# A change to a kernel

A Trainium2 kernel in raw Bass. Each change is traced through the code before it is run; then its result is given, and at the end why.

## The inputs

From the reference program:

~~~python
kernel_name = 'mk_seq_postln_d1_jaxref_r4_fa05a4'
~~~

The reference program's inputs, by name, type and shape:

~~~text
L0_attn_x: float32 [8, 1024, 256]
L0_attn_Wq: float32 [256, 256]
L0_attn_bq: float32 [256]
L0_attn_Wk: float32 [256, 256]
L0_attn_bk: float32 [256]
L0_attn_Wv: float32 [256, 256]
L0_attn_bv: float32 [256]
L0_attn_Wo: float32 [256, 256]
L0_attn_bo: float32 [256]
L0_ffn_router_w0: float32 [256, 32]
L0_ffn_wg0: float32 [32, 256, 128]
L0_ffn_wu0: float32 [32, 256, 128]
L0_ffn_wd0: float32 [32, 128, 256]
L0_ffn_router_w1: float32 [256, 32]
L0_ffn_wg1: float32 [32, 256, 128]
L0_ffn_wu1: float32 [32, 256, 128]
L0_ffn_wd1: float32 [32, 128, 256]
~~~

## The kernel

This version passes the check below. Parts that the changes do not touch are left out, as marked.

~~~python
import numpy as np
import math
import concourse.bass as bass
from concourse import mybir
from contextlib import ExitStack
F32, BF16, I32, U32 = mybir.dt.float32, mybir.dt.bfloat16, mybir.dt.int32, mybir.dt.uint32
F32R = mybir.dt.float32r
ALU, ACT, AX = mybir.AluOpType, mybir.ActivationFunctionType, mybir.AxisListType
P = 128
L, D, H, DH = 1024, 256, 16, 16
DC = D // P
G = 4
HALF = 512
KC = L // P
UPB = H // G
STEPS = (L // HALF) * KC
SPB = UPB * STEPS
# ... lines 18 to 32 left out
EPS = 1e-5
NE, HID, NG, TOPK = 32, 128, 2, 2
RSQRT_SEED = 0x5F3759DF
def n_tiles(tokens):
# ... lines 37 to 42 stand in the diff
    at, out = 0, {}
    for name, width in (("ident", P), ("iota", max(n_tiles(nb * L), nb * NE)), ("scan", KC), ("pid", 1), ("spots", TOPK)):
        out[name] = (at, width)
        at += width
# ... lines 47 to 55 left out
def schedule(nb):
    b_jobs, a_jobs = {}, {}
    put = lambda jobs, t, *job: jobs.setdefault(t, []).append(job)
# ... lines 59 to 62 left out
        for c, at in enumerate((start - 56, start - 24)):
# ... lines 64 to 70 left out
        at = chain_at(nb, b)
# ... lines 72 to 82 left out
        at = dict(O=22, norm=23, scale=38, T=48, L=50, x1=48, top2=55, exp=67, route=68, choose=69, marks=72, R=75, ranks=76,
                  rank_sums=77, choices=81)
        rate = 1
    else:
        at = dict(O=22, norm=23, scale=38, T=40, L=41, x1=40, top2=43, exp=45, route=46, choose=46, marks=47, R=48, ranks=49,
                  rank_sums=50, choices=52, table=53, E=55)
# ... lines 89 to 97 left out
ROW = D + 1
NSET = 5
SPILL = 3 * P
LISTS = NG * TOPK
QUARTERS = 4
QUARTER = L // QUARTERS
HEADS, LONE_HEADS = (0, 2, 1, 3), (0, 1, 2, 3)
MAX_STEPS, NORM_STEPS, TOP_STEPS, ROUTE_STEPS, RANK_STEPS = 2, 2 * KC + 13, 2 * KC * NG + 2, 8, 11
# ... lines 106 to 117 stand in the diff
    return nb * L - 2 * P
def region(nb):
    return P + home(nb)
# ... lines 121 to 124 left out
def program(nc, nb, dram, cols, width):
    b_jobs, a_jobs = schedule(nb)
    n_steps = SPB * nb
    first = min(b_jobs)
    steps_end = n_steps + PV_LAG
    n_units = UPB * nb
    n_blank = NG * NE // BLANK
    heads_of = lambda t: HEADS if t + LEAD < n_steps else LONE_HEADS
# ... lines 133 to 138 left out
    for t in range(first, steps_end):
        if 0 <= t < n_steps:
            for j in heads_of(t):
                b_no[("S", t, j)] = nb_all
# ... lines 143 to 146 left out
        if 0 <= t + LEAD < n_steps:
# ... lines 148 to 152 left out
        if t + LEAD == n_steps - 1:
            b_lone, a_lone = nb_all, na_all
    with ExitStack() as ctx:
        ps = lambda name, shape: ctx.enter_context(nc.psum_tensor(name, shape, F32))
        sem = lambda name: ctx.enter_context(nc.semaphore(name))
        class Region:
            def __init__(self, at, end):
                self.at, self.end = at, end
            def tensor(self, name, shape, dt=F32):
                t = nc.alloc_sbuf_tensor_at(name + "_sb", shape, dt, offset=self.at)
                self.at += -(-math.prod(shape[1:]) * (2 if dt == BF16 else 4) // 32) * 32
                assert self.at <= self.end, (name, self.at, self.end)
                return t
        kept = Region(SBUF_FROM, SBUF_TO)
        sb = kept.tensor
        keep = {
            "rank": sb("rank", [P, TOPK, NG, 2 * KC]),
            "expert": sb("expert", [P, TOPK, NG, 2 * KC]),
            "listed": sb("listed", [P, TOPK, NG, 2 * KC], I32),
            "weight": sb("weight", [P, TOPK, NG, nb * KC]),
            "spill": sb("spill", [P, NG, NE]),
            "counts": sb("counts", [P, nb + 1, NG, NE]),
            "consts": sb("consts", [P, width]),
            "place": sb("place", [P, TOPK, nb * KC], I32),
        }
        early_row = sb("early_row", [2, P], I32)
        WGU, WD, WE = NE * DC * 2 * HID, D, NE // WCHUNK
# ... lines 180 to 182 left out
        w0 = Region(w0_at, w1_at)
        sb = w0.tensor
        x_t = sb("x_t", [P, DC, L])
        w_q, w_k, w_v = (sb(n, [P, DC, D]) for n in ("w_q", "w_k", "w_v"))
# ... lines 187 to 193 left out
        w_o = sb("w_o", [P, DC, D])
# ... lines 195 to 199 left out
        w1 = Region(w1_at, t_at)
        sb = w1.tensor
        q_stack[1], k_stack[1] = sb("q_stack1", [P, PAIRS_U, L]), sb("k_stack1", [P, PAIRS_U, L])
        o_feat_at = w1.at
        o_feat[1] = sb("o_feat1", [P, DC, L])
        o_den = sb("o_den", [P, DC, L])
        y = sb("y", [P, KC, D])
        v_sb[1] = sb("v_sb1", [P, KC * H * VW + DH])
        logits = sb("logits", [P, KC * NG, NE])
        shifted = sb("shifted", [P, KC * NG * NE + KC * NG])
        top_val = sb("top_val", [P, KC * NG, 8])
        top_idx = sb("top_idx", [P, KC * NG, 8], U32)
        hot = [sb(f"hot{i}", [P, NG, KC, NE], BF16) for i in range(TOPK)]
        totals_at = w1.at
        totals, incl = (sb(n, [P, NG * NE * KC]) for n in ("totals", "incl"))
        den = sb("den", [P, H * L // P])
        denom = sb("denom", [P, KC * NG])
        stats, mean_var = sb("stats", [P, KC, 6]), sb("mean_var", [P, KC, 2])
        rstd, half_var, newton, shift = (sb(n, [P, KC]) for n in ("rstd", "half_var", "newton", "shift"))
        spilling = sb("spilling", [P, NG])
        tri_bf, ones_bf = (sb(n, [P, P], BF16) for n in ("tri_bf", "ones_bf"))
# ... lines 221 to 225 left out
        attn = Region(t_at, SBUF_TO)
        sb = attn.tensor
        x_rows = [sb(f"x_rows{i}", [P, ROW]) for i in range(2)]
        tiles_at = attn.at
        probs = [sb(f"probs{i}", [P, G, HALF]) for i in range(NPR)]
        o_raw = sb("o_raw", [P, 2, HALF])
        stage = [sb(f"stage{i}", [P, TOPK, ROW]) for i in range(2)]
        bo_row = sb("bo_row", [P, D])
        blank_row = sb("blank", [P, ROW])
        bias = sb("bias", [P, 3, DC])
        listed = keep["listed"]
# ... lines 237 to 240 left out
        x1_of = lambda b: x1_cols(parts[0][:, :, :].rearrange("p n l -> p (n l)") if b < nb - 2 else v_sb[b % 2][:, 0:KC * D])
        first_k_swapped = y[:, 0:L // D, :].rearrange("p t d -> p (t d)")
        swapped_of = lambda b, c, which: first_k_swapped if (b, c, which) == (0, 0, 1) else swapped_tile[:, :]
        ps_a = [ps(f"ps_a{i}", [P, 2, HALF]) for i in range(NAR)]
        ps_b = [ps(f"ps_b{i}", [P, HALF]) for i in range(NBR)]
        ps_o = ps("ps_o", [P, HALF])
# ... lines 247 to 268 left out
        s_pool, s_mask = sem("pool_step"), sem("upper_parts_made")
# ... lines 270 to 278 left out
        s_list = [sem(f"rows_listed{i}") for i in range(2)]
        s_table, s_owner = sem("table_step"), sem("owners_made")
        consts = keep["consts"]
# ... lines 282 to 285 left out
        pool_no = {}
        k_step = lambda b, c: SPB * b + (-48, -16)[c]
        pool_order = []
        for b in range(nb):
            for c in range(DC):
                pool_order.append((k_step(b, c), "split", (b, c)))
            pool_order.append((SPB * b + (57 if b < nb - 1 else SPB), "bias_y", (b,)))
            if b < nb - 1:
                pool_order.append((SPB * (b + 1) + 8, "norm_o", (b,)))
                pool_order.append((chain_at(nb, b)["choose"], "choose", (b,)))
                pool_order.append((chain_at(nb, b)["rank_sums"], "rank_sums", (b,)))
# ... lines 297 to 305 left out
        listed_before = lambda b, t: 16 * (LISTS * (b * KC // 2 + (t // 2 if b < nb - 2 else 0)) + (TOPK * (t // 2) if b == nb - 2 else 0))
# ... lines 307 to 313 left out
        def rotate(eng, b, c, which):
# ... lines 315 to 319 left out
            eng.tensor_tensor(f[:, :], f[:, :], trig[:, 0, :], ALU.mult).then_inc(s_pool, 1)
            eng.tensor_tensor(swapped, swapped, trig[:, 1, :], ALU.mult).then_inc(s_pool, 1)
            eng.wait_ge(s_pool, at + 2)
            eng.tensor_tensor(f[:, :], f[:, :], swapped, ALU.add).then_inc(s_pool, 1)
        def lower(eng, b, c, which):
# ... lines 325 to 330 left out
            eng.tensor_tensor(parts[which][:, 1, :], feat[which][:, :], parts[which][:, 0, :],
                              ALU.subtract).then_inc(s_pool, 1)
        def upper(vec, b, c, which):
            n = b * DC + c
            vec.wait_ge(s_pool, pool_no[("split", (b, c))] + 3 * (which + 1))
# ... lines 336 to 343 left out
        def norm_o(eng, b):
# ... lines 345 to 347 left out
            for c in range(DC):
                o = o_feat[b % 2][:, c, :]
                eng.tensor_tensor(o, o, o_den[:, c, :], ALU.mult).then_inc(s_pool, 1)
                eng.wait_ge(s_pool, at + 2 * c + 1)
                eng.tensor_scalar(o, o, bias[:, 2, c:c + 1], None, ALU.add).then_inc(s_pool, 1)
        def choose(pool, b):
# ... lines 354 to 361 left out
            pool.tensor_scalar(keep["weight"][:, 0, :, tile], by(denom[:, :]), 0.5, None, ALU.mult).then_inc(s_route, 1)
            for kk in range(TOPK):
                pool.tensor_copy(keep["expert"][:, kk, :, half], by(top_idx[:, :, kk])).then_inc(s_route, 1)
            pool.wait_ge(s_route, at + 5)
            pool.tensor_tensor(keep["weight"][:, 1, :, tile], by(exps[:, n * NE:]),
                               keep["weight"][:, 0, :, tile], ALU.mult).then_inc(s_route, 1)
        def rank_sums(pool, b):
# ... lines 369 to 375 left out
            pool.tensor_tensor(get(totals[:, :]), get(totals[:, :]),
                              keep["counts"][:, b, :, :].unsqueeze(3).to_broadcast([P, NG, NE, KC]), ALU.add).then_inc(s_rank, 1)
            pool.wait_ge(s_rank, at + 4)
            pool.tensor_tensor(keep["counts"][:, b + 1, :, :], keep["counts"][:, b, :, :],
                              get(incl[:, :])[:, :, :, KC - 1], ALU.add).then_inc(s_rank, 1)
# ... lines 381 to 397 left out
        def spread_inverse(eng, b, heads):
            if b:
                eng.wait_ge(s_pool, norm_o_done(b - 1))
# ... lines 401 to 417 left out
        def attention_sync(sp):
# ... lines 419 to 425 left out
            def swap(b, c, which):
                sp.wait_ge(s_bdrain, b_no[("QK"[which], b, c, QUARTERS - 1)] + 1)
                if which == 1 and (b, c) != (0, 0):
                    sp.wait_ge(s_pool, pool_no[("split", (b, c))] + 3)
                elif (b, c) != (0, 0):
                    sp.wait_ge(s_pool, split_done(b * DC + c - 1))
# ... lines 432 to 434 left out
            def parts_out(b, c, which):
                sp.wait_ge(s_pool, pool_no[("split", (b, c))] + 7 + which)
# ... lines 437 to 439 left out
            def first_stack():
                first_part(sp, 1, 0)
                sp.wait_ge(s_pool, SPLIT_STEPS)
                first_part(sp, 1, 1)
            def stack(u):
# ... lines 445 to 447 left out
                if u >= NSTK:
                    sp.wait_ge(s_bfill, b_no[("S", STEPS * (u - NSTK + 1) - 1, heads_of(STEPS * (u - NSTK + 1) - 1)[-1])] + 1)
# ... lines 450 to 491 left out
            def residual(b):
# ... lines 493 to 495 left out
                else:
                    sp.wait_ge(s_pool, SPLIT_STEPS)
# ... lines 498 to 502 left out
            def stage_in(b, t):
                m = b * KC + t
                sp.wait_ge(s_x1, 16 * (b + 1))
                if m >= 2:
                    sp.wait_ge(s_list[t % 2], listed_before(b, t))
                sp.dma_start(stage[t % 2][:, :, 0:D], dram["x1"][m * P:(m + 1) * P, :].unsqueeze(1).to_broadcast([P, TOPK, D])
                             ).then_inc(s_stage[t % 2], 16)
            def first_gate_up(c):
                sp.wait_ge(s_bfill, b_no[("V", nb - 1, KC - 1)] + 1)
                sp.wait_ge(s_pool, split_done(nb * DC - 1))
                sp.wait_ge(s_parts, 16 * 2 * nb * DC)
                if c >= 6:
                    sp.wait_ge(s_bfill, b_no[("S", STEPS * (n_units - 2) - 1, heads_of(STEPS * (n_units - 2) - 1)[-1])] + 1)
                load_gate_up(sp, 0, c)
            def first_down(c):
                if c < 4:
                    sp.wait_ge(s_bfill, b_no[("S", STEPS * (n_units - 1) - 1, heads_of(STEPS * (n_units - 1) - 1)[-1])] + 1)
                elif c < 6:
# ... lines 521 to 524 left out
            def first_rows():
                for n in range(2):
                    load_rows(sp, n)
            turns = []
            for i in range(n_blank):
                turns.append(((i + 1) * (n_steps - 8) / (n_blank + 1) + 0.5, 9, blank, (i,)))
            for b in range(nb):
                for c in range(DC):
                    t = k_step(b, c)
                    turns.append((t + 1, 0, swap, (b, c, 0)))
                    turns.append((t + 3, 0, swap, (b, c, 1)))
                    turns.append((t + 13, 0, parts_out, (b, c, 0)))
                    turns.append((t + 14, 0, parts_out, (b, c, 1)))
                    for g in (2 * c, 2 * c + 1):
                        u = UPB * b + g
                        if u:
                            turns.append((max(t + 15, STEPS * (u - 2) + 1), 1, stack, (u,)))
                        else:
                            turns.append((t + 12, 0, first_stack, ()))
                turns.append((SPB * b + 54, 4, residual, (b,)))
                if b + 1 < nb:
                    turns.append((SPB * (b + 1) + 3, 4, den_in, (b,)))
                    turns.append((SPB * (b + 1) + 6, 4, den_out, (b,)))
                    turns.append((chain_at(nb, b)["x1"], 5, x1_out, (b,)))
                    turns.append((SPB * b + 3, 6, next_x, (b + 1,)))
                    for t in range(KC):
                        at, rate = list_at(nb, b, t)
                        turns.append((at - 1.5 * LISTS / rate, 7, stage_in, (b, t)))
            for u in range(n_units):
                turns.append((STEPS * u - 3, 2, max_row, (u,)))
                if u + 1 < n_units:
                    turns.append((STEPS * (u + 1) + 2, 3, o_out, (sp, u)))
            start = SPB * (nb - 1)
            for c, at in enumerate((5, 8, 11, 14, 17, 20, 33, 35)):
# ... lines 559 to 565 stand in the diff
        def attention_gpsimd(pool):
            for i in range(NSTK):
                for n, lo in enumerate((SIDE // 2, SIDE + SIDE // 2)):
                    pool.memset(k_stack[i][lo:lo + SIDE // 2, :, :], -1.0).then_inc(s_ones, 1)
# ... lines 570 to 579 left out
            for _, name, args in pool_order:
                if name == "split" and args == (0, 0):
                    pool.wait_ge(s_pool, SPLIT_STEPS)
                elif name == "split":
# ... lines 584 to 587 left out
                elif name == "bias_y":
                    b, = args
                    pool.wait_ge(s_y, FIRST_Y + 16 * (b + 1))
                    pool.tensor_tensor(y[:, :, :], y[:, :, :], bo_row[:, :].unsqueeze(1).to_broadcast([P, KC, D]),
                                       ALU.add).then_inc(s_pool, 1)
                elif name == "norm_o":
                    norm_o(pool, *args)
                elif name == "choose":
                    choose(pool, *args)
                elif name == "rank_sums":
                    rank_sums(pool, *args)
                elif name == "list":
# ... lines 600 to 606 left out
                    pool.tensor_copy(rows[:, :, D:ROW].bitcast(I32), keep["place"][:, :, m:m + 1]).then_inc(s_marked, 1)
                    pool.wait_ge(s_marked, m + 1)
                    step, rate = list_at(nb, b, t)
                    for n, (g, kk) in enumerate((g, kk) for g in range(NG if b < nb - 2 else 1) for kk in range(TOPK)):
                        pool.wait_ge(s_pv, min(step - 1 + n // rate, n_steps))
                        scatter_rows(pool, rows[:, kk, :], g, kk, listed[:, kk, g, at:at + 1], dram).then_inc(s_list[t % 2], 16)
        def attention_scalar(act):
            filled = [0]
            def first_stack():
                first_part(act, 0, 0)
                act.wait_ge(s_pool, SPLIT_STEPS - 1)
# ... lines 618 to 622 left out
            def features(which, b, c, q):
                src = arrived()
                if q == 0 and (b, c) != (0, 0):
                    act.wait_ge(s_pool, split_done(b * DC + c - 1))
                act.activation(feat[which][:, q * QUARTER:(q + 1) * QUARTER], src[:, 0:QUARTER], ACT.Identity,
                               bias=bias[:, which, c:c + 1]).then_inc(s_bdrain, 1)
            def values(b, i):
# ... lines 630 to 632 left out
                act.activation(v_sb[b % 2][:, i * H * VW:(i + 1) * H * VW].rearrange("p (h d) -> p h d", d=VW)[:, :, 0:DH],
                               src[:, 0:D].rearrange("p (h d) -> p h d", d=DH), ACT.Copy).then_inc(s_bdrain, 1)
# ... lines 635 to 647 left out
            for t in range(first, steps_end):
                if t == k_step(0, 0) + 1:
                    first_stack()
                for k in range(2):
                    if 0 <= t < n_steps:
                        for j in heads_of(t)[2 * k:2 * k + 2]:
# ... lines 654 to 656 left out
                            act.activation(probs[t % NPR][:, j, :], src[:, :], ACT.Exp,
                                           scale=float(DH) ** -0.5).then_inc(s_bdrain, 1)
# ... lines 659 to 685 left out
        def attention_tensor(pe):
# ... lines 687 to 735 left out
            def project_out(b, i):
                out = a_tile()
                pe.wait_ge(s_pool, norm_o_done(b))
# ... lines 739 to 783 left out
            def pv(t):
# ... lines 785 to 787 left out
                pe.wait_ge(s_bdrain, b_no[("S", t, heads_of(t)[-1])] + 1)
# ... lines 789 to 830 left out
        def attention_vector(vec):
# ... lines 832 to 836 left out
            def add_heads(b, i):
                src = arrived()
                vec.wait_ge(s_pool, pool_no[("bias_y", (b,))] + 1)
                vec.tensor_tensor(y[:, i, :], src[:, 0, 0:D], y[:, i, :], ALU.add).then_inc(s_adrain, 1)
# ... lines 841 to 901 left out
            def route(b):
# ... lines 903 to 905 left out
                vec.tensor_reduce(denom[:, :], exps[:, 0:n * NE].rearrange("p (a e) -> p a e", e=NE), AX.X, ALU.add).then_inc(s_route, 1)
# ... lines 907 to 929 left out
            def ranks_of_choices(b):
# ... lines 931 to 935 left out
                vec.tensor_reduce(keep["rank"][:, 0, :, half], ii, AX.X, ALU.add).then_inc(s_rank, 1)
                yield 6
                vec.tensor_reduce(keep["rank"][:, 1, :, half], rr, AX.X, ALU.add).then_inc(s_rank, 1)
                yield 6
                vec.wait_ge(s_rank, at + 10)
                if b >= 2:
                    for i in range(2):
                        vec.wait_ge(s_list[i], 16 * LISTS * KC // 2 * (b - 1))
                vec.scalar_tensor_tensor(listed[:, :, :, half], keep["expert"][:, :, :, half], float(region(nb)),
                                         keep["rank"][:, :, :, half], ALU.mult, ALU.add).then_inc(s_rank, 1)
# ... lines 946 to 956 left out
            chores.append((chain_at(nb, nb - 2)["table"], 7, early_table()))
            def between(t):
                room = 4 if 0 <= t + LEAD < n_steps else 1 << 30
# ... lines 960 to 970 left out
            vec.memset(keep["counts"][:, 0, :, :], float(P)).then_inc(s_set, 1)
            for kk in range(TOPK):
                vec.tensor_scalar(keep["place"][:, kk, :], con("iota")[:, 0:nb * KC], float(TOPK * P), con("spots")[:, kk:kk + 1],
# ... lines 974 to 983 left out
            for t in range(first, steps_end):
                ta = t + LEAD
                if 0 <= ta < n_steps:
# ... lines 987 to 989 left out
                    for k in range(2):
                        src = arrived()
                        vec.tensor_reduce(maxima[u % 2][:, 1 - k, i:i + 1], src[:, :, :].rearrange("p a q -> p (a q)"), AX.X,
                                          ALU.max).then_inc(s_adrain, 1)
                between(t)
                for name, *args in a_jobs.get(t, []):
                    if name == "O":
                        add_heads(*args)
                    elif name == "L":
                        take_logits(*args)
                    elif name == "R":
# ... lines 1001 to 1004 left out
        tiles = Region(tiles_at, SBUF_TO)
        sb = tiles.tensor
        x_rows += [sb(f"x_rows{i}", [P, ROW]) for i in range(2, NXG)]
        x_cols = [sb(f"x_cols{i}", [P, DC, P]) for i in range(NXT)]
# ... lines 1009 to 1023 stand in the diff
        down_at = lambda g: (WE if g == 0 else 0) * WD
        acc = w_gu[0][:, :].rearrange("p (t d) -> p t d", d=D)
        pair_of = lambda x: x.rearrange("p (k d) -> p k d", k=TOPK)
        ring = [b[:, :, 0:D] for b in back[0:NBK]] + [pair_of(w_d[:, (NE * WD + i * TOPK * D):(NE * WD + (i + 1) * TOPK * D)]) for i in range(2)]
        at_end = [pair_of(w_gu[1][:, i * TOPK * D:(i + 1) * TOPK * D]) for i in range(KC)]
        cut_room = Region(w1_at, w1_at + 16 * L)
        ones = cut_room.tensor("ones", [P, P])
        cuts_in = [cut_room.tensor(f"cuts_in{h}", [P, P]) for h in range(2)]
        spare_at = cut_room.tensor("spare_at", [P, 2])
        def table_room(room, S, halves):
            return dict(whole=room("whole", [P, S], I32), bounds=room("bounds", [P, NE + S]), ones=room("table_ones", [P, S]),
                        width=room("width", [P, S]), ends=room("ends", [P, S]), off=room("off", [P, S]),
                        below=room("below", [P, halves, S]), picked=room("picked", [P, halves, S]),
                        **{name: room("table_" + name, [P, halves, NE]) for name in ("mine", "part")},
# ... lines 1038 to 1050 stand in the diff
            below, picked = (k[x][:, :, 0:S] for x in ("below", "picked"))
            ids, seg, base, first, held, moved = (k[x][:, :] for x in ("ids", "seg", "base", "first", "held", "moved"))
            part = k["part"][:, :, :]
            each = lambda x, n: x.unsqueeze(1).to_broadcast([P, halves, n])
            of_tile = lambda x, n: x.unsqueeze(2).to_broadcast([P, halves, n])
            expert = early_owner[:, 0:1] if early else owner_of[g][:, 0, :]
            row = early_owner[:, 1:2] if early else owner_of[g][:, 1, :]
            def step(ins):
                ins.then_inc(s_table, 1)
                table_steps[0] += 1
                vec.wait_ge(s_table, table_steps[0])
            step(vec.memset(ones_s, 1.0))
            yield
# ... lines 1064 to 1072 stand in the diff
            yield
            step(vec.tensor_scalar(whole, whole, 7, None, ALU.arith_shift_right))
            yield
            step(vec.tensor_copy(bounds[:, NE:NE + S], whole))
            yield
            step(vec.tensor_tensor(width, bounds[:, NE:NE + S], bounds[:, 0:S], ALU.subtract))
            yield
            step(vec.tensor_tensor_scan(ends, ones_s, width, 0.0, ALU.mult, ALU.add))
            yield
            step(vec.tensor_tensor(off, ends, bounds[:, NE:NE + S], ALU.subtract))
            yield
            for h in range(halves):
                step(vec.tensor_scalar(ids[:, h:h + 1], con("pid"), float(h * P), None, ALU.add))
            yield
            step(vec.tensor_tensor(below, each(ends, S), of_tile(ids, S), ALU.is_le))
            yield
            step(vec.tensor_reduce(seg, below, AX.X, ALU.add))
            yield
            step(vec.tensor_scalar(seg, seg, float(S - 1), None, ALU.min))
            yield
            step(vec.tensor_tensor(below, each(con("iota")[:, 0:S], S), of_tile(seg, S), ALU.is_equal))
            yield
            step(vec.tensor_tensor(picked, below, each(off, S), ALU.mult))
# ... lines 1096 to 1107 stand in the diff
            yield
            step(vec.tensor_tensor(first, ids, base, ALU.subtract))
            yield
            step(vec.tensor_scalar(first, first, float(P), float(2 * P), ALU.mult, ALU.add))
            yield
            if not early:
                step(vec.tensor_tensor(part, mine, each(keep["counts"][:, nb, g, :], NE), ALU.mult))
                yield
                step(vec.tensor_reduce(held, part, AX.X, ALU.add))
                yield
                step(vec.tensor_tensor(part, mine, each(keep["spill"][:, g, :], NE), ALU.mult))
                yield
                step(vec.tensor_reduce(moved, part, AX.X, ALU.add))
                yield
                step(vec.tensor_tensor(held, first, held, ALU.min))
                yield
                step(vec.scalar_tensor_tensor(moved, held, float(region(nb)), moved, ALU.is_gt, ALU.mult))
                yield
                step(vec.tensor_tensor(again_of[g][:, :], first, held, ALU.subtract))
                yield
                step(vec.tensor_tensor(first, held, moved, ALU.add))
                yield
            step(vec.scalar_tensor_tensor(row, expert, float(region(nb)), first, ALU.mult, ALU.add))
            yield
            vec.tensor_scalar(row, row, float(-P), None, ALU.add).then_inc(s_owner if early else s_cuts, 1)
# ... lines 1133 to 1138 left out
        for job, slot in ([(("O", i), O_AT + i) for i in range(KC)] + [(("T", i), T_AT + i) for i in range(KC // 2)]
                          + [(("L", i), L_AT + i) for i in range(KC // 2)] + [(("R", i), R_AT + i) for i in range(2)]
                          + [((name, g), OWNER_AT[g] + i) for g in range(NG) for i, name in ((0, "W"), (2, "C"))]):
# ... lines 1142 to 1144 left out
        assert OWNER_AT[0] + 2 < EARLY - NXG
        uses = []
        for t in range(TT):
            b, i = divmod(t, KC)
            uses.append((NT + FIRST_AT + 2 * t, 0, t))
            uses.append((NT + n_covered(b) + LAST_AT + (2 if b < nb - 2 else 1) * i, 1, t))
# ... lines 1151 to 1165 left out
        s_x = [sem(f"x_rows_in{i}") for i in range(NXG)]
# ... lines 1167 to 1169 left out
        s_placed = [sem(f"y_placed{i}") for i in range(NY)]
        s_again, s_remarked = [sem(f"stage_again{i}") for i in range(2 * NBK)], sem("stage_remarked")
        s_listed = [sem(f"stage_listed{i}") for i in range(2 * NBK)]
# ... lines 1173 to 1177 left out
        last_order = [*range(NBK, KC), *range(NBK)]
        relist = [(1, nb - 2, t) for t in range(KC)] + [(g, nb - 1, t) for g in range(NG) for t in last_order]
        staged_at = [t if b == nb - 1 else t % NBK for _, b, t in relist]
        use_of_place = [staged_at[:m + 1].count(staged_at[m]) for m in range(len(relist))]
        def attention_over(eng):
            eng.wait_ge(s_pv, n_steps)
# ... lines 1184 to 1194 left out
        def placed(eng, n):
            eng.wait_ge(s_placed[n % NY], 16 * (n // NY + 1))
        def stored(eng, n):
            for i in range(NY):
# ... lines 1199 to 1209 left out
        def owners_known(eng, n):
            if n == 0:
                eng.wait_ge(s_adrain, na_all)
            elif n == EARLY:
                eng.wait_ge(s_cdrain, c_no["W", 0] + 1)
            elif n == NT:
                eng.wait_ge(s_cdrain, c_no["W", 1] + 1)
        def load_rows(sp, n):
            g = n // NT
            owners_known(sp, n)
# ... lines 1220 to 1228 stand in the diff
                all_listed(sp, 3 * KC)
            if n >= NXG:
                sp.wait_ge(s_tx, n - NXG + 1)
                sp.wait_ge(s_spot, n - NXG + 1)
            row, _, at, col = owner_at(n)
            at = sp.value_load(row[at:at + 1, col:col + 1], min_val=0, max_val=list_rows(nb) - P)
            sp.dma_start(x_rows[n % NXG][:, :], dram["rows"][g][bass.ds(at, P), :]).then_inc(s_x[n % NXG], 16)
        def finish_sync(sp):
            def load_stage(m):
# ... lines 1238 to 1241 left out
                sp.dma_start(back[i][:, :, 0:D], dram["x1"][n * P:(n + 1) * P, :].unsqueeze(1).to_broadcast([P, TOPK, D])
                             ).then_inc(s_again[i], 16)
            def chain():
# ... lines 1245 to 1249 left out
                sp.dma_start(den[:, :], dram["den"][b].rearrange("h (a l) -> (h a) l", a=P // H)).then_inc(s_den, 16)
                yield DEN_AT
                sp.wait_ge(s_recip, b + 1)
# ... lines 1253 to 1259 stand in the diff
            def stages():
                for m in range(KC):
                    yield 1 + 4 * m
                    load_stage(m)
                for m in range(KC, 2 * KC):
                    yield STAGE_AT + m - KC
# ... lines 1266 to 1268 left out
            def weights():
                for i, c in enumerate((0, 1, 4, 5, 6, 7, 2, 3)):
                    yield W1_AT + 6 * i
# ... lines 1272 to 1274 left out
                    if c == 2:
                        all_listed(sp, 3 * KC - NBK)
# ... lines 1277 to 1319 left out
        def finish_gpsimd(pool):
            def place_y(n):
                pool.wait_ge(s_yr, n + 1)
                pool.indirect_dma_start(dram["y"][n // NT],
                                        bass.IndirectOffsetOnAxis(ap=spot[n % NSP][:, :], axis=0),
                                        y_rows[n % NY][:, :], None).then_inc(s_placed[n % NY], 16)
            def mark(m):
# ... lines 1327 to 1329 left out
                pool.tensor_copy(back[i][:, :, D:ROW].bitcast(I32), keep["place"][:, :, n:n + 1]).then_inc(s_remarked, 1)
# ... lines 1331 to 1334 left out
            def listing():
# ... lines 1336 to 1342 left out
                for m in range(KC, 2 * KC):
                    yield MARK_AT + (m - KC) // 2
                    mark(m)
                pool.wait_ge(s_remarked, 2 * KC)
                for m in range(KC, 2 * KC):
                    yield LIST_AT[0] + 2 * (m - KC)
                    if m == KC:
                        pool.wait_ge(s_rank, RANK_STEPS * (nb - 1) + LAST_RANK_STEPS)
                    scatter(m, 0)
# ... lines 1352 to 1360 stand in the diff
                place_y(n)
                run(n)
        def finish_scalar(act):
            b = nb - 1
            def columns(n):
# ... lines 1366 to 1368 left out
                if n - NXT + 1 > 0:
                    act.wait_ge(s_gu, n - NXT + 1)
                act.activation(x_cols[n % NXT][:, :, :], ps_x[n % 2][:, 0:DC, :], ACT.Copy).then_inc(s_xc, 1)
            def silu(n):
                act.wait_ge(s_gu, n + 1)
                if n >= NGU:
                    act.wait_ge(s_hid, n - NGU + 1)
# ... lines 1376 to 1381 stand in the diff
            def drains():
                for i in range(KC // 2):
                    yield T_AT + i + 1
                    act.wait_ge(s_cfill, c_no[("T", i)] + 1)
                    act.activation(x1_of(b)[:, 2 * i:2 * i + 2, :, :], ps_id[:, :].rearrange("p (a b c) -> p a b c", a=2, b=DC),
                                   ACT.Copy).then_inc(s_cdrain, 1)
            def chain():
# ... lines 1389 to 1398 stand in the diff
                act.wait_ge(s_top, TOP_STEPS * b + KC * NG + 2)
                act.activation(exps[:, :], shifted[:, :], ACT.Exp).then_inc(s_eexp, 1)
            def finish():
# ... lines 1402 to 1430 left out
        def finish_tensor(pe):
            b = nb - 1
            def transpose_x(n):
                if n == 0:
                    attention_over(pe)
                pe.wait_ge(s_x[n % NXG], 16 * (n // NXG + 1))
                if n - 1 > 0:
                    pe.wait_ge(s_xc, n - 1)
                for dc in range(DC):
                    ins = pe.transpose(ps_x[n % 2][:, dc, :], x_rows[n % NXG][:, dc * P:(dc + 1) * P], con("ident"))
                ins.then_inc(s_tx, 1)
            def gate_up(n, e):
# ... lines 1443 to 1445 left out
                elif g == 1 and i < NE and i % WE == 0:
# ... lines 1447 to 1450 left out
                for dc in range(DC):
                    ins = pe.matmul(ps_g[n % NGU][:, 0:2 * HID], x_cols[n % NXT][:, dc, :],
# ... lines 1453 to 1460 left out
            def down(n, e):
# ... lines 1462 to 1464 left out
                elif g == 1 and i < NE and i % WE == 0:
# ... lines 1466 to 1469 left out
                elif n > 0:
                    pe.wait_ge(s_yr, n if n <= TWO_Y else n - 1)
                pe.matmul(y_bank(n)[:, 0:D], hidden_t[n % 2][:, :], w_d[:, bass.ds(e * D + down_at(g), D)],
                          start=True, stop=True).then_inc(s_down, 1)
            def project_out(i):
                pe.wait_ge(s_norm2, 2 * DC)
                for c in range(DC):
                    ins = pe.matmul(ps_id[:, 0:D], o_feat[b % 2][:, c, i * P:(i + 1) * P], w_o[:, c, :],
# ... lines 1478 to 1539 left out
        def finish_vector(vec):
# ... lines 1541 to 1546 left out
            def drains():
                for i in range(KC):
                    yield O_AT + i + 1
                    drained("O", i)
                    if i == 0:
                        vec.wait_ge(s_pool, pool_no[("bias_y", (b,))] + 1)
                    vec.tensor_tensor(y[:, i, :], ps_id[:, 0:D], y[:, i, :], ALU.add).then_inc(s_cdrain, 1)
# ... lines 1554 to 1575 left out
            def chain():
# ... lines 1577 to 1623 left out
                vec.tensor_reduce(denom[:, :], exps[:, 0:n_log * NE].rearrange("p (a e) -> p a e", e=NE), AX.X, ALU.add).then_inc(s_route, 1)
# ... lines 1625 to 1649 left out
                vec.tensor_tensor(get(totals[:, :]), get(totals[:, :]),
                                  keep["counts"][:, b, :, :].unsqueeze(3).to_broadcast([P, NG, NE, KC]), ALU.add).then_inc(s_rank, 1)
                vec.tensor_tensor(keep["counts"][:, nb, :, :], keep["counts"][:, b, :, :],
                                  get(incl[:, :])[:, :, :, KC - 1], ALU.add).then_inc(s_rank, 1)
# ... lines 1654 to 1659 left out
                vec.scalar_tensor_tensor(move[:, :, :], keep["counts"][:, nb, :, :], float(region(nb)), number, ALU.is_gt,
                                         ALU.mult).then_inc(s_spill, 1)
                vec.wait_ge(s_spill, 1)
                vec.tensor_reduce(spilling[:, :], move[:, :, :], AX.X, ALU.max).then_inc(s_spill, 1)
# ... lines 1664 to 1666 left out
                vec.tensor_scalar(move[:, :, :], move[:, :, :], float(SPILL), float((NE + 1) * region(nb) - home(nb)), ALU.mult, ALU.add).then_inc(s_spill, 1)
                vec.wait_ge(s_spill, 4)
                vec.scalar_tensor_tensor(move[:, :, :], number, float(-region(nb)), move[:, :, :], ALU.mult, ALU.add).then_inc(s_spill, 1)
# ... lines 1670 to 1672 left out
                vec.tensor_scalar(far, rr, float(region(nb)), None, ALU.is_ge).then_inc(s_rank, 1)
# ... lines 1674 to 1684 left out
                vec.tensor_reduce(keep["rank"][:, 0, :, half], ii, AX.X, ALU.add).then_inc(s_rank, 1)
                yield R_AT + 7
                vec.wait_ge(s_rank, at + 10)
                vec.tensor_reduce(keep["rank"][:, 1, :, half], rr, AX.X, ALU.add).then_inc(s_rank, 1)
                vec.wait_ge(s_rank, at + 12)
                for i in range(2):
                    vec.wait_ge(s_list[i], listed_before(b - 1, KC))
                vec.scalar_tensor_tensor(listed[:, :, :, half], keep["expert"][:, :, :, half], float(region(nb)),
                                         keep["rank"][:, :, :, half], ALU.mult, ALU.add).then_inc(s_rank, 1)
# ... lines 1694 to 1696 left out
                for g in range(NG):
# ... lines 1698 to 1704 left out
                    for h in range(2):
                        vec.tensor_scalar(cuts_in[h][:, :], con("ident"), again_of[g][:, h:h + 1], None, ALU.mult).then_inc(s_cuts, 1)
                        vec.tensor_scalar(spare_at[:, h:h + 1], con("pid"), float(tokens * TOPK + h * P * P), None, ALU.add).then_inc(s_table, 1)
# ... lines 1708 to 1713 left out
            def tile_work(n):
                if n < N:
# ... lines 1716 to 1722 left out
                    if n < EARLY:
                        vec.tensor_copy(spot[n % NSP][:, :], place).then_inc(s_spot, 1)
# ... lines 1725 to 1804 left out
def inverse_root(vec, s_done, at, var, rstd, half_var, scratch):
# ... lines 1806 to 1808 left out
    vec.tensor_scalar(rstd[:, :].bitcast(I32), half_var[:, :].bitcast(I32), 1, None, ALU.arith_shift_right).then_inc(s_done, 1)
    yield 1
    vec.wait_ge(s_done, at + 2)
    vec.tensor_scalar(rstd[:, :].bitcast(I32), rstd[:, :].bitcast(I32), -1.0, float(RSQRT_SEED), ALU.mult, ALU.add).then_inc(s_done, 1)
# ... lines 1813 to 1877 left out
    nb = arrays["x"].shape[0]
# ... lines 1879 to 1884 left out
~~~

## The check

Each version is built for the chip and then run in the instruction-level simulator with its race detector on. The run must end, and the outputs must be finite and agree with the reference within bounds. A version can fail by a data race, a semaphore race, a deadlock, NaN or inf, wrong values, a read of memory that it has not written, or a refusal by the build. The simulator fills memory that was never written with NaN and refuses most reads of bytes that still belong to an earlier tile.

## Change 1, to the kernel above

~~~diff
--- before.py
+++ after.py
@@ -37,6 +37,8 @@
     return (tokens * TOPK + NE * (P - 1)) // P
 def n_early(tokens):
     return -(-((tokens - L) * TOPK - NE * (P - 1)) // P)
+def n_first(nb):
+    return -(-((nb - 2) * L * TOPK - NE * (P - 1)) // P)
 def n_covered(b):
     return ((b + 1) * L * TOPK + NE * (P - 1)) // P
 def const_layout(nb):
@@ -106,12 +108,12 @@
 SPLIT_STEPS = 8
 SPILL_STEPS = 5
 LAST_RANK_STEPS = 13
-NXG, NXT, NY, NBK = 8, 3, 6, 4
-NSP = 2 * NY
+NXG, NXT, NY, NBK, NSP = 8, 3, 8, 4, 12
 DEN_AT, NORM_AT, O_AT, SCALE_AT, T_AT, L_AT, TOP_AT, R_AT = 2, 10, 15, 26, 27, 31, 36, 44
-OWNER_AT, LIST_AT, MARK_AT, STAGE_AT, W1_AT = (58, 68), (51, 84), 41, 33, 84
+OWNER_AT, LIST_AT, MARK_AT, STAGE_AT, W1_AT = (58, 68), (51, 76), 41, 33, 84
 FIRST_AT, LAST_AT, ADD_LAG = 9, 7, 4
 AHEAD = 8
+FIRST_ROWS_AT = 57.6
 NGU, HT_LAG, DOWN_LAG = 3, 2, 3
 TWO_Y = OWNER_AT[1] + 4
 def home(nb):
@@ -559,7 +561,7 @@
                 turns.append((start + at, 8, first_gate_up, (c,)))
             for c, at in ((4, 37), (5, 38), (6, 46), (7, 47), (0, 49), (1, 50), (2, 51), (3, 52)):
                 turns.append((start + at, 8, first_down, (c,)))
-            turns.append((n_steps - 0.5, 9, first_rows, ()))
+            turns.append((start + FIRST_ROWS_AT, 9, first_rows, ()))
             turns.sort(key=lambda x: (x[0], x[1]))
             for _, _, transfer, args in turns:
                 transfer(*args)
@@ -1009,15 +1011,16 @@
         gate = [sb(f"gate{i}", [P, HID]) for i in range(NGU)]
         hidden = [sb(f"hidden{i}", [P, HID]) for i in range(NGU)]
         hidden_t = [sb(f"hidden_t{i}", [P, P]) for i in range(2)]
-        y_rows = [sb(f"y_rows{i}", [P, D]) for i in range(NY)]
+        spot = [sb(f"spot{i}", [P, 1], I32) for i in range(NSP)]
+        y_rows = [sb(f"y_rows{i}", [P, D]) for i in range(NY - 2)]
         back = [sb(f"back{i}", [P, TOPK, ROW]) for i in range(NBK)]
         more = Region(o_feat_at, o_feat_at + 16 * L)
         back += [more.tensor(f"back{i}", [P, TOPK, ROW]) for i in range(NBK, 2 * NBK)]
         spare = sb("spare", [P, 2, NG, P])
         owner_row = [sb(f"owner_row{g}", [4, P], I32) for g in range(NG)]
-        spot = [sb(f"spot{i}", [P, 1], I32) for i in range(NSP)]
         stats2, mean_var2 = sb("stats2", [P, 2, KC, 6]), sb("mean_var2", [P, 2, KC, 2])
         rstd2, half_var2, newton2, shift2 = (sb(n, [P, 2, KC]) for n in ("rstd2", "half_var2", "newton2", "shift2"))
+        y_rows += [sb(f"y_rows{i}", [P, D]) for i in range(NY - 2, NY)]
         weights0, weights1 = Region(w0_at, w1_at), Region(w1_at, t_at)
         w_gu = [weights0.tensor("w_gu0", [P, WGU]), weights1.tensor("w_gu1", [P, WGU])]
         w_d = weights0.tensor("w_d", [P, (NE + WE) * WD])
@@ -1038,13 +1041,13 @@
                         **{name: room("table_" + name, [P, halves]) for name in ("ids", "seg", "base", "first", "held", "moved")})
         early_room = Region(totals_at, totals_at + 16 * HALF)
         early_owner = early_room.tensor("early_owner", [P, 2])
-        early_table_room = table_room(lambda name, *x: early_room.tensor("early_" + name, *x), NE, 1)
+        early_table_room = table_room(lambda name, *x: early_room.tensor("early_" + name, *x), (nb - 1) * NE, 1)
         table_of_all = table_room(cut_room.tensor, nb * NE, 2)
         owner_of = [cut_room.tensor(f"owner{g}", [P, 2, 2]) for g in range(NG)]
         again_of = [cut_room.tensor(f"again{g}", [P, 2]) for g in range(NG)]
         table_steps = [0]
         def owner_table(vec, g, early):
-            S, halves = (NE, 1) if early else ((2 * NE, 2) if g == 0 else (nb * NE, 2))
+            S, halves = ((nb - 1) * NE, 1) if early else (nb * NE, 2)
             k = early_table_room if early else table_of_all
             whole, ones_s, width, ends, off = (k[x][:, 0:S] for x in ("whole", "ones", "width", "ends", "off"))
             bounds = k["bounds"]
@@ -1064,9 +1067,10 @@
             step(vec.memset(bounds[:, 0:NE], 0.0))
             yield
             if g == 0:
-                step(vec.tensor_scalar(whole[:, 0:NE], keep["counts"][:, nb - 1, 0, :], float(P), float(-P), ALU.max, ALU.add))
+                step(vec.tensor_scalar(whole[:, 0:(nb - 1) * NE].rearrange("p (b e) -> p b e", e=NE), keep["counts"][:, 1:nb, 0, :],
+                                       float(P), float(-P), ALU.max, ALU.add))
                 if not early:
-                    step(vec.tensor_scalar(whole[:, NE:S], keep["counts"][:, nb, 0, :], float(P), -1.0, ALU.max, ALU.add))
+                    step(vec.tensor_scalar(whole[:, (nb - 1) * NE:S], keep["counts"][:, nb, 0, :], float(P), -1.0, ALU.max, ALU.add))
             else:
                 step(vec.tensor_scalar(whole.rearrange("p (b e) -> p b e", e=NE), keep["counts"][:, 1:nb + 1, 1, :], float(P + 1), -1.0,
                                        ALU.max, ALU.add))
@@ -1096,12 +1100,9 @@
             yield
             step(vec.tensor_reduce(base, picked, AX.X, ALU.add))
             yield
-            if S == NE:
-                mine = below
-            else:
-                mine = k["mine"][:, :, :]
-                step(vec.tensor_reduce(mine, below.rearrange("p h (b e) -> p h e b", e=NE), AX.X, ALU.add))
-                yield
+            mine = k["mine"][:, :, :]
+            step(vec.tensor_reduce(mine, below.rearrange("p h (b e) -> p h e b", e=NE), AX.X, ALU.add))
+            yield
             step(vec.tensor_tensor(part, mine, each(con("iota")[:, 0:NE], NE), ALU.mult))
             yield
             step(vec.tensor_reduce(expert, part, AX.X, ALU.add))
@@ -1220,9 +1221,12 @@
             if n == 0:
                 sp.wait_ge(s_blank, 16 * (n_blank + NG))
                 for i in range(2):
-                    sp.wait_ge(s_list[i], listed_before(nb - 2, KC))
+                    sp.wait_ge(s_list[i], listed_before(nb - 3, KC))
             elif n == 2:
                 attention_over(sp)
+            elif n == n_first(nb):
+                for i in range(2):
+                    sp.wait_ge(s_list[i], listed_before(nb - 2, KC))
             elif n == EARLY:
                 all_listed(sp, 2 * KC)
             elif n == NT:
@@ -1253,7 +1257,7 @@
                 sp.dma_start(dram["inv"][b].rearrange("h (a l) -> (h a) l", a=P // H), den[:, :]).then_inc(s_den, 16)
                 yield DEN_AT + 1
                 spread_inverse(sp, b, range(0, H, 2))
-                yield SCALE_AT + 3
+                yield SCALE_AT + 4
                 sp.wait_ge(s_scaled, KC * nb)
                 sp.dma_start(dram["x1"][b * L:(b + 1) * L, :].rearrange("(t p) d -> p t d", p=P),
                              y[:, :, :]).then_inc(s_x1, 16)
@@ -1352,9 +1356,9 @@
                     yield LIST_AT[0] + 2 * (m - KC) + 1
                     scatter(m, 1)
                 for m in range(2 * KC, 3 * KC):
-                    yield LIST_AT[1] + 4 * (m - 2 * KC)
+                    yield LIST_AT[1] + 8 * (m - 2 * KC)
                     scatter(m, 0)
-                    yield LIST_AT[1] + 4 * (m - 2 * KC) + 2
+                    yield LIST_AT[1] + 8 * (m - 2 * KC) + 4
                     scatter(m, 1)
             run = paced(listing())
             for n in range(N):
@@ -1376,6 +1380,10 @@
                 act.activation(gate[n % NGU][:, :], ps_g[n % NGU][:, 0:HID], ACT.Silu).then_inc(s_silu, 1)
             def rows_out(m):
                 act.wait_ge(s_down, m + 1)
+                if m == NY - 2:
+                    act.wait_ge(s_pool, pool_no[("bias_y", (nb - 1,))] + 1)
+                    for i in range(2):
+                        act.wait_ge(s_list[i], listed_before(nb - 2, KC))
                 if m >= NY:
                     placed(act, m - NY)
                 act.activation(y_rows[m % NY][:, :], y_bank(m)[:, 0:D], ACT.Copy).then_inc(s_yr, 1)
@@ -1389,10 +1397,10 @@
                 for i in range(4):
                     yield DEN_AT + 3 + i
                     spread_inverse(act, b, range(4 * i + 1, 4 * i + 4, 2))
-                for i in range(2):
+                for i in range(KC // 2):
                     yield SCALE_AT + i
                     act.wait_ge(s_norm, NORM_STEPS * nb)
-                    for a in range(4 * i, 4 * i + 4):
+                    for a in (2 * i, 2 * i + 1):
                         act.activation(y[:, a, :], y[:, a, :], ACT.Identity, bias=shift[:, a:a + 1],
                                        scale=rstd[:, a:a + 1]).then_inc(s_scaled, 1)
                 yield TOP_AT + 1
~~~

### Trace

1. The hunks, in order.
- `n_first(nb)`: new tile count from (nb-2) batches.
- Constants: NY 6→8, NSP stays 12, `LIST_AT[1]` 84→76, new `FIRST_ROWS_AT`.
- `first_rows` moves from `n_steps - 0.5` to `start + 57.6` on the sync queue.
- `tiles` region: `spot` moves ahead of `y_rows`; `y_rows6`, `y_rows7` are added at the end.
- The early table room grows from S = NE to (nb-1)·NE inside `early_room`.
- `owner_table`: new S; `whole` built from `counts[:, 1:nb]`; `mine` always reduced.
- `load_rows`: the wait at n = 0 drops to `listed_before(nb - 3, KC)`; the old wait moves to `n == n_first(nb)`.
- x1 store yields one slot later; group-1 scatters are re-paced.
- `rows_out`: waits on `s_pool` and `s_list` at `m == NY - 2`.
- Scale activations: 4×2 in place of 2×4.

2. Sizes. "r4" in the name suggests nb = 4, used below. STEPS = 16, SPB = 64, start = 192, n_steps = 256, so `first_rows` sits at 249.6. n_first = ceil((4096-4064)/128) = 1. n_early = ceil((6144-4064)/128) = 17, taken as EARLY, consistent with `OWNER_AT[0] + 2 < EARLY - NXG` failing to hold at 17. That assert needs EARLY > 68, so the pairing is wrong for nb = 4.

3. Correction. EARLY ≥ 69 needs (nb-1)·2048 - 4064 > 68·128 = 8704, so nb ≥ 8. With nb = 8: n_early = ceil((14336-4064)/128) = 81, n_first = ceil((12288-4064)/128) = 65, n_tiles = (16384+4064)//128 = 159. n_first = 65 is distinct from 0, 2 and 81, so its `elif` branch is reached. The halves = 2 tables cover 256 ≥ 159 tiles; nb = 16 would give 287, so nb lies in 8 to 14. EARLY's definition is left out.

4. Does the early table fit `Region(totals_at, totals_at + 16 * HALF)`, 8192 bytes? With nb = 8, S = 224, halves = 1. `early_owner` 32; `whole` 896; `bounds` 1024; `ones`, `width`, `ends`, `off` 3584; `below`, `picked` 1792; `mine`, `part` 256; six small tensors 192. Total 7776 ≤ 8192, assert holds. At nb = 9 the sum is 8800 and the assert fires; the re-sizing fits only nb = 8. `totals` and `incl` are 2048 bytes each, so the old room (1632 bytes) lay inside `totals`, and the new one runs well past `incl`.

5. What lies under bytes 4096 to 7776 from `totals_at`? `den` is [P, 128] fp32, 4096–4608; `denom` 4608–4672; `stats` 4672–4864; `mean_var` 4864–4928; `rstd`, `half_var`, `newton`, `shift` 4928–5056; `spilling` 5056–5088; `tri_bf` 5088–5344; `ones_bf` 5344–5600. Correction of the size of `totals`: NG·NE·KC = 2·32·8 = 512 fp32 = 2048 bytes, which confirms the figure above. The new table's layout: `whole` 32–928, `bounds` 928–1952, `table_ones` 1952–2848, `width` 2848–3744, `ends` 3744–4640, `off` 4640–5536, `below` 5536–6432, `picked` 6432–7328, `mine` 7328–7456, `part` to 7584, small tensors to 7776.

6. Are those bytes dead when the early table runs? It is queued at `chain_at(nb, nb - 2)["table"]`, during the last batch's attention. `tensor_tensor_scan(ends, ...)` overwrites `den`; `tensor_tensor(off, ...)` overwrites `stats` through `tri_bf` and the first 192 bytes of `ones_bf`; `below` takes the rest of `ones_bf` and reaches into the tensors of lines 221 to 225, which are left out. `den`, `denom`, `stats`, `rstd` and `spilling` are scratch rewritten for batch nb-1 (`sp.dma_start(den[:, :], ...)`, `tensor_reduce(denom...)`, `tensor_reduce(spilling...)`). `tri_bf` and `ones_bf` are by name constant matrices for the rank matmuls (job "R", paired with the bf16 `hot`). The finish phase still schedules `("R", i)` at `R_AT + i` for batch nb-1, after the early table.

7. Is `tri_bf` rewritten before that use? No printed line writes it; the lines that write and read it are left out. If it is written once at set-up, the last batch's R matmuls read bytes last written under the name `early_off`, and the simulator refuses such a matmul's read of bytes belonging to another tile. Before that, ordering matters: the vector write of `off` against TensorE's R reads for batch nb-2. The table follows `rank_sums` and `choices` (R=48, ranks=49, rank_sums=50, choices=52, table=53), and the vector engine drains "R" via `arrived()` before it, so the reads are ordered. `den`: `den_out` reads it for batch nb-2 at SPB·(nb-1)+6; the vector norm chain depends on `project_out`, which waits `norm_o_done(b)`, downstream of the inverse store. That chain orders it.

8. A check on step 5 against the printed declaration: `sb(n, [P, NG * NE * KC]) for n in ("totals", "incl")` gives 4096 bytes together, half the room's 8192 bound. The bound therefore guards nothing about the second half; the old table simply never reached it. The overlap with `tri_bf` and `ones_bf` at 5088–5600 is certain from the printed sizes.

9. Table logic. `whole[:, 0:224]` rearranged to [P, 7, 32] matches `counts[:, 1:8, 0, :]`; the tail `whole[:, 224:256]` matches `counts[:, nb]`. `iota` is max(159, 256) wide, enough for S = 256. `mine` is written by the reduce before `part` reads it. Floors of counts after batches 0 to nb-3 sum to more than (12288-4064)/128 = 64.25, so tiles 0–64 hold only rows of batches ≤ nb-3.

10. Waits. `listed_before(5, 8)` = 16·4·(20+4) = 1536, all lists of batches 0–5. `listed_before(6, 8)` = 16·(4·24+8) = 1664, met in `load_rows` at n = 65, ahead of any tile of batch 6. 1536 is a boundary that `stage_in` already waits on for (6, 0), which gates the later scatters, so only one set of increments meets it.

11. `tiles` layout. In `attn`, from `tiles_at`: `probs`, `o_raw`, then `stage`, `bo_row`, `blank`, `bias`. The two added `y_rows` add 2 KiB at the end and may land on `stage` or `bo_row`; the waits at m = 6 on `bias_y` and `s_list` precede the first writes to `y_rows[6]` and `y_rows[7]`. NPR and NXG-dependent offsets against `bias` cannot be formed. With the n = 0 wait weakened, other `tiles` tensors over `stage` no longer get the order from 1664 through it; `y_rows` at m = 6 has its own wait.

12. Pacing. Scale activations still give 8 increments, a = 0..7, ending at SCALE_AT+3, before the store at SCALE_AT+4. Group-1 scatters run from 76 to 76+56+4 = 136 < NT = 159. `spot` has 12 slots against NY = 8; its reuse wait is left out.

13. Weighing. The one defect the printed sizes establish is the early table growing from 1632 to 7776 bytes over `den` through `ones_bf` and beyond. Its writes appear ordered after earlier readers, so a race ranks below. The last batch's rank matmuls then need `tri_bf` and `ones_bf`, with no printed rewrite, on every schedule. The forecast is a refused read of bytes belonging to another tile; a race at the overwrite or wrong ranks come next, and a pass needs those constants to be rebuilt in unprinted lines.

Verdict before the run: it reads memory that it has not written, or goes out of bounds (chance of passing: 22 in 100).

### Result

The version read memory that it had not written, or went out of bounds.

~~~text
RuntimeError: Attempt to read data for sbuf tensor router_sb_99 (id: 56) accessed memory that's potentially conflicting with
  - early_below_sb_184 (line 164, 
~~~

## Trying a fix

Steps 4 to 6 and 13 found the overrun. The message, cut after "(line 164, ", names `router_sb_99` as read and `early_below_sb_184` as its overwriter. Step 5 puts `below` at 5536 to 6432, past `ones_bf`, so `router` is likely in left-out lines there. A repair must fit the table inside `totals` and `incl`, 4096 bytes.

~~~diff
--- before.py
+++ after.py
@@ -1040,7 +1040,15 @@
                         **{name: room("table_" + name, [P, halves, NE]) for name in ("mine", "part")},
                         **{name: room("table_" + name, [P, halves]) for name in ("ids", "seg", "base", "first", "held", "moved")})
-        early_room = Region(totals_at, totals_at + 16 * HALF)
+        early_room = Region(totals_at, totals_at + 2 * 4 * NG * NE * KC)
         early_owner = early_room.tensor("early_owner", [P, 2])
-        early_table_room = table_room(lambda name, *x: early_room.tensor("early_" + name, *x), (nb - 1) * NE, 1)
+        early_bounds = early_room.tensor("early_bounds", [P, nb * NE])
+        early_line = [early_room.tensor(f"early_line{i}", [P, (nb - 1) * NE]) for i in range(3)]
+        early_table_room = dict(whole=early_line[2][:, :].bitcast(I32), bounds=early_bounds, ones=early_line[0],
+                                width=early_line[1], ends=early_line[2], off=early_bounds[:, NE:nb * NE],
+                                below=early_line[0][:, :].unsqueeze(1), picked=early_line[1][:, :].unsqueeze(1),
+                                mine=early_room.tensor("early_table_mine", [P, 1, NE]),
+                                part=early_bounds[:, 0:NE].unsqueeze(1),
+                                **{name: early_room.tensor("early_table_" + name, [P, 1])
+                                   for name in ("ids", "seg", "base", "first", "held", "moved")})
         table_of_all = table_room(cut_room.tensor, nb * NE, 2)
         owner_of = [cut_room.tensor(f"owner{g}", [P, 2, 2]) for g in range(NG)]
~~~

At nb = 8 the room now takes 32 + 1024 + 3 * 896 + 128 + 192 = 4064 bytes of 4096, so nothing past `incl` is touched. Each shared line is dead before its next name is written, and `step` waits between the two. The risks are a view form that the build refuses, a left-out user of the old tensors, and a hidden fault in the weakened `load_rows` wait or the moved `tiles`. A pass is more likely than not. Chance of passing: 75 in 100.

The patched version passed the check.

The run confirms the overrun as the only fault the check found, in the simulator alone; the patched version was not run on a chip. It cures the fault and keeps `(nb - 1) * NE`, at the price of shared lines. "A repair must fit the table inside `totals` and `incl`" is too strong: other dead bytes would serve as well, though the printed lines do not settle which bytes outside these two are dead. "`step` waits between the two" fails for `off`, written by the instruction that last reads `bounds`.

## Why change 1 failed

The deciding rule comes from the check: most reads of bytes that now belong to another tensor are refused. `Region.tensor` asserts only against the region's own end, and that end lay beyond the dead scratch. In the passing kernel `S = NE` kept the table inside `totals`. On a chip the overwrite is physical, since `alloc_sbuf_tensor_at` gives fixed offsets; the read would likely get table values in place of router weights (not run).

The trace in hindsight. The mechanism was right; the victim named was not the one reported. Steps 4, 5 and 8 decided it. Steps 7 and 13 expected the refusal at `tri_bf` or `ones_bf`, from names alone; the tensor reported is among the left-out ones that step 6 placed under `below`. Its declaration, load and read are not printed; its place follows from the message and the printed sizes. Step 2's nb = 4 was a wrong guess: step 3 ruled it out and left 8 to 14, and the bound in step 4 left 8. This rests on `EARLY` being `n_early`, whose use is left out. Step 11's doubt over `y_rows` and `stage` rested on left-out sizes; the patched version keeps those lines and passed. Whether `tri_bf` is rebuilt stays unsettled, since the patched table no longer reaches it.

To carry over. When a scratch table that aliases other SBUF tensors at a fixed offset grows, add up its bytes and list every tensor under the new extent. Check that the region's bound is no later than the end of the dead tensors, and that no tensor whose present value is still to be read lies under the table.
